# A change to a kernel

A Trainium2 kernel in raw Bass. Each change is traced through the code before it is run; then its result is given, and at the end why.

## The inputs

From the reference program:

~~~python
kernel_name = 'mk_gnn_resnorm_d4_gnn_r32_740c87'
~~~

The reference program's inputs, by name, type and shape:

~~~text
x: float32 [3125, 256]
src: int32 [53125]
dst: int32 [53125]
edge_weight: float32 [53125]
L0_gnn_W1l: float32 [512, 256]
L0_gnn_b1l: float32 [512]
L0_gnn_W1r: float32 [512, 256]
L0_gnn_W2l: float32 [256, 512]
L0_gnn_b2l: float32 [256]
L0_gnn_W2r: float32 [256, 512]
L1_gnn_Wn: float32 [3, 256, 256]
L1_gnn_bn: float32 [3, 256]
L1_gnn_Ws: float32 [3, 256, 256]
L1_gnn_bs: float32 [3, 256]
L2_gnn_W1: float32 [256, 256]
L2_gnn_W2: float32 [256, 256]
L2_gnn_b: float32 [256]
L3_gnn_W: float32 [256, 256]
L3_gnn_att_src: float32 [8, 32]
L3_gnn_att_dst: float32 [8, 32]
L3_gnn_bias: float32 [256]
L3_gnn_ln_gamma: float32 [256]
L3_gnn_ln_beta: float32 [256]
~~~

## The kernel

This version passes the check below. Parts that the changes do not touch are left out, as marked.

~~~python
from contextlib import ExitStack
import numpy as np
import concourse.bass as bass
from concourse import mybir
F32 = mybir.dt.float32
BF16 = mybir.dt.bfloat16
I32 = mybir.dt.int32
ALU = mybir.AluOpType
ACT = mybir.ActivationFunctionType
AX_X = mybir.AxisListType.X
P = 128
NODES = 3125
EDGES = 53125
DIM = 256
HIDDEN = 512
HOPS = 3
HEADS = 8
HEAD_DIM = DIM // HEADS
HEAD_ROW = HEAD_DIM + 1
ATT_ROW = HEADS * HEAD_ROW
NODE_TILES = -(-NODES // P)
PADDED_NODES = NODE_TILES * P
LAST_ROWS = NODES - (NODE_TILES - 1) * P
WINDOWED_NODES = PADDED_NODES + P
# ... lines 25 to 33 stand in the diff
PAD_NODE = PADDED_NODES - 1
RECORD = 4
BIG = 1.0e30
LN_EPS = 1e-5
K_IN = DIM // P
K_HID = HIDDEN // P
class Program:
    ENGINES = ("pe", "dve", "act", "pool", "sp")
    def __init__(self, nc, stack):
        self.nc, self.stack = nc, stack
        self.queue = {e: [] for e in self.ENGINES}
        self.done = {e: stack.enter_context(nc.semaphore(f"done_{e}")) for e in self.ENGINES}
        self.count = {}
    def sem(self, name):
        return self.stack.enter_context(self.nc.semaphore(name))
    def op(self, e, fn, *waits, sem=None, by=1):
        sem = self.done[e] if sem is None else sem
        self.count[sem.name] = self.count.get(sem.name, 0) + by
        waits = [w for w in waits if w is not None]
        def emit(eng):
            for s, v in waits:
                eng.wait_ge(s, v)
            fn(eng).then_inc(sem, by)
        self.queue[e].append(emit)
        return sem, self.count[sem.name]
    def dma(self, e, sem, out, in_, *waits):
        return self.op(e, lambda eng: eng.dma_start(out, in_), *waits, sem=sem, by=16)
    def last(self, e):
        return self.done[e], self.count.get(self.done[e].name, 0)
# ... lines 63 to 69 left out
def residual_gnn(nc, a, out):
    with ExitStack() as stack:
        pr = Program(nc, stack)
        def sb(name, shape, dt=F32):
            return stack.enter_context(nc.sbuf_tensor(name, shape, dt))
        x = sb("x_nodes", [P, NODE_TILES, DIM])
        xT = sb("x_features", [P, K_IN, PADDED_NODES])
        agg = sb("aggregate", [P, 3, WINDOWED_NODES])
        own = sb("own_term", [P, NODE_TILES, ATT_ROW])
        rows = sb("gathered_rows", [P, UNROLL, ATT_ROW])
        onehot = sb("edge_to_window", [P, UNROLL, P])
        src_lo_hot = sb("src_lo_onehot", [P, UNROLL, P], BF16)
        src_hi_hot = sb("src_hi_onehot", [P, UNROLL, 32], BF16)
        w_a = sb("weights_a", [P, 2048])
        w_b = sb("weights_b", [P, K_HID, 2 * DIM])
        w_c = sb("weights_c", [P, HOPS, 2, K_IN, DIM])
        hidden = sb("hidden", [P, 2 * K_HID * 512])
        tmp = sb("tmp", [P, 4, ATT_ROW])
        stage = tmp
        src = sb("src", [P, EDGE_TILES], I32)
        src_i = hidden[:, 0:EDGE_TILES].bitcast(I32)
        src_lo = sb("src_lo", [P, EDGE_TILES])
# ... lines 92 to 97 stand in the diff
        iota = sb("iota", [P, P])
        part_i = sb("partition_i", [P, 1], I32)
        part = sb("partition", [P, 1])
        ident = sb("identity", [P, P])
        ones = sb("ones", [P, P])
        zeros_b = sb("zeros_bf16", [P, P], BF16)
        b1 = sb("bias_hidden", [P, K_HID])
        brow = sb("bias_rows", [P, 8, DIM])
        B_HID2, B_HOP, B_L2, B_ATT, B_GAMMA, B_BETA = 0, 1, 4, 5, 6, 7
        att = sb("attention_vectors", [P, 2, DIM])
# ... lines 108 to 110 left out
        out_cnt = sb("out_count", [P, NODE_TILES])
# ... lines 112 to 117 left out
        rdeg = sb("inverse_root_degree", [P, NODE_TILES])
        sq = sb("squares", [P, NODE_TILES])
        late, at = w_c[:, :, :, :, :].rearrange("p a b c d -> p (a b c d)"), [0]
        def part_of_late(n, pattern, **dims):
            lo = at[0]
# ... lines 123 to 127 left out
        window = part_of_late(UNROLL * 2 * HEADS, "p (k h) -> p k h", h=2 * HEADS)
# ... lines 129 to 135 left out
        psum = [stack.enter_context(nc.psum_tensor(f"bank{i}", [P, 512], F32)) for i in range(8)]
        def dram(name, r, c):
            return nc.dram_tensor(name, (r, c), F32, kind="Internal").ap()
        t_u = dram("table_hidden", PADDED_NODES, DIM)
        t_x = [dram(f"table_hop{i}", PADDED_NODES, DIM) for i in range(HOPS)]
        t_g = dram("table_scaled", PADDED_NODES, DIM)
        t_h = dram("table_heads", PADDED_NODES, ATT_ROW)
        t_as = dram("table_a_src", PADDED_NODES, HEADS)
        t_am = dram("table_a_dst_max", WINDOWED_NODES, 2 * HEADS)
        t_sort = nc.dram_tensor("table_edges_by_src", (PADDED_EDGES, RECORD), I32, kind="Internal").ap()
        t_run = dram("table_running_max", P * EDGE_TILES, HEADS)
        s_row = [pr.sem(f"rows_landed{k}") for k in range(UNROLL)]
        s_hot = pr.sem("onehot_built")
        s_mm = pr.sem("tile_multiplied")
        s_acc = pr.sem("tile_accumulated")
        s_load = [pr.sem(f"load{k}") for k in range(3)]
        s_tab = pr.sem("table_written")
        s_out = pr.sem("output_written")
        passes = [0]
        def tile_rows(j):
            return LAST_ROWS if j == NODE_TILES - 1 else P
        turn, reader = [0], {}
        def bank():
            i = 4 + turn[0] % 4
            turn[0] += 1
            return i, psum[i], reader.get(i)
# ... lines 162 to 168 left out
        V = lambda fn, *w: pr.op("dve", fn, *w)
        A = lambda fn, *w: pr.op("act", fn, *w)
        T = lambda fn, *w: pr.op("pe", fn, *w)
        pr.op("pool", lambda e: e.iota(iota_i, [[1, P]], base=0, channel_multiplier=0))
        c_iota = pr.op("pool", lambda e: e.iota(part_i[:, :], [[0, 1]], base=0, channel_multiplier=1))
        l_edge = None
        for o, i in ((src[:, :], a["src_t"]), (dst[:, :], a["dst_t"]), (weight[:, :], a["w_t"]),
                     (base[:, :], a["dst_t"][0:1, :].broadcast_to([P, EDGE_TILES]))):
            l_edge = pr.dma("sp", s_load[0], o, i)
        l_x = pr.dma("act", s_load[1], x[:, :, :], a["x"].rearrange("(t p) d -> p t d", p=P))
        s_w = pr.sem("weights_loaded")
# ... lines 180 to 189 left out
        for r, n in ((B_HID2, "b2"), (B_L2, "l2b"), (B_ATT, "l3bias"), (B_GAMMA, "gamma"), (B_BETA, "beta")):
            W(brow[:, r, :], a[n].broadcast_to([P, DIM]))
        for h in range(HOPS):
            W(brow[:, B_HOP + h, :], a["bn"][h:h + 1, :].broadcast_to([P, DIM]))
            W(own[:, h, 0:DIM], a["bs"][h:h + 1, :].broadcast_to([P, DIM]))
        for r, n in enumerate(("att_src", "att_dst")):
            l_w = W(att[:, r, :], a[n].broadcast_to([P, DIM]))
        c1 = V(lambda e: e.tensor_copy(iota[:, :], iota_i), c_iota)
        c2 = V(lambda e: e.tensor_copy(part[:, :], part_i[:, :]))
        c_id = V(lambda e: e.tensor_scalar(ident[:, :], iota[:, :], part[:, 0:1], None, ALU.is_equal), c2)
# ... lines 200 to 214 stand in the diff
            for j in range(NODE_TILES):
                i, ps, freed = bank()
                t = read(j)
                T(lambda e, ps=ps, t=t: e.transpose(ps[:, 0:P], t[:, 0:P], ident[:, :]), freed, ready(j), c_id)
                m = T(lambda e, ps=ps, t=t: e.transpose(ps[:, P:2 * P], t[:, P:2 * P], ident[:, :]))
                tok = A(lambda e, ps=ps, j=j: e.copy(xT[:, :, j * P:(j + 1) * P],
# ... lines 221 to 233 stand in the diff
                for t in range(EDGE_TILES):
                    e.wait_ge(s_mm, mm0 + t - UNROLL + 1)
                    e.indirect_dma_start(out=rows[:, t % UNROLL, 0:width], out_offset=None, in_=table,
                                         in_offset=bass.IndirectOffsetOnAxis(ap=index[:, t:t + 1], axis=0)
                                         ).then_inc(s_row[t % UNROLL], 16)
# ... lines 239 to 289 stand in the diff
                                     start=False, stop=False, skip_group_check=True)
# ... lines 291 to 301 stand in the diff
            toks = []
            for j in range(NODE_TILES):
                t = load_y(j)
                b = V(lambda e, j=j: e.bn_stats(stats[:, j, :], x[:, j, :]), t)
                toks.append(V(lambda e, j=j: e.bn_aggr(mv[:, j, :], stats[:, j, :]), b))
            r = inverse_std(toks[-1])
            for j in range(NODE_TILES):
                o = V(lambda e, j=j: e.tensor_scalar(x[:, j, :], x[:, j, :], mv[:, j, 0:1], rstd[:, j:j + 1],
                                                     ALU.subtract, ALU.mult), r)
                finish(j, o)
        def inverse_std(ready):
# ... lines 313 to 321 stand in the diff
        unit = ones[0:1, 0:1]
        sc = V(lambda e: e.tensor_tensor_scan(cum, unit.broadcast_to([1, PADDED_NODES]), cnt[0:1, 0:PADDED_NODES],
                                              0.0, ALU.mult, ALU.add), pass_done, c_one)
        for j in range(NODE_TILES):
            T(lambda e, j=j, ps=ps: e.matmul(ps[:, j:j + 1], cnt[0:1, j * P:(j + 1) * P], ones[0:1, 0:1],
                                             start=True, stop=True), freed, sc)
            m = T(lambda e, j=j, ps=ps: e.matmul(ps[:, 32 + j:33 + j], cum[0:1, j * P:(j + 1) * P],
                                                 ones[0:1, 0:1], start=True, stop=True))
        V(lambda e, ps=ps: e.tensor_copy(ends[:, :], ps[:, 32:32 + NODE_TILES]), m)
        t1 = V(lambda e, ps=ps: e.tensor_copy(in_cnt[:, :], ps[:, 0:NODE_TILES]))
        reader[i] = t1
        t2 = V(lambda e: e.tensor_scalar(mask[:, :], in_cnt[:, :], 0.0, None, ALU.is_gt), t1)
        V(lambda e: e.tensor_scalar(maskb[:, :], mask[:, :], 1.0, BIG, ALU.subtract, ALU.mult), t2)
# ... lines 335 to 348 left out
        for c in range(nchunk):
# ... lines 350 to 352 left out
            for mt in range(K_HID):
                i, ps, freed = bank()
# ... lines 355 to 361 left out
                reader[i] = tok
                made.append(tok)
            for jj in range(wdt // P):
                j = n0 // P + jj
                i, ps, freed = bank()
                for mt in range(K_HID):
                    m = T(lambda e, ps=ps, c=c, mt=mt, jj=jj: e.matmul(ps[:, :], hid[:, c % 2, mt, jj * P:(jj + 1) * P],
                                                                       w_b[:, mt, :], start=(mt == 0), stop=(mt == K_HID - 1)),
                          freed if mt == 0 else None, made[-1])
                hid_read[c % 2] = m
                cp = A(lambda e, ps=ps, j=j: e.copy(stage[:, j % 4, 0:DIM], ps[:, 0:DIM]), m, staged.get(j % 4))
                reader[i] = V(lambda e, ps=ps, j=j: e.tensor_tensor(own[:, j, 0:DIM], own[:, j, 0:DIM], ps[:, DIM:2 * DIM],
                                                                    ALU.add), m, xb, cp)
# ... lines 375 to 386 stand in the diff
            m = T(lambda e, ps=ps, j=j: e.transpose(ps[:, P:2 * P], agg[:, 1, j * P:(j + 1) * P], ident[:, :]))
            reader[i] = V(lambda e, ps=ps, j=j: e.scalar_tensor_tensor(
                out=x[:, j, :], in0=ps[:, 0:DIM], scalar=rcnt[:, j:j + 1], in1=own[:, j, 0:DIM],
                op0=ALU.mult, op1=ALU.add), m)
            return reader[i]
        x_tok = {}
        def keep(j, tok):
            x_tok[j] = tok
        layer_norm(y0, keep)
        def write_table(tab, src_ap, tok, width=DIM):
            t = None
            for j in range(NODE_TILES):
                t = pr.dma("sp", s_tab, tab[j * P:(j + 1) * P, :], src_ap(j), tok(j))
            return t
        def own_product(weights, bias=None):
            tok = None
            for j in range(NODE_TILES):
                i, ps, freed = bank()
# ... lines 405 to 413 left out
        def sort_by_source():
# ... lines 415 to 417 left out
            i, ps, freed = bank()
            free = pr.last("pe")
            deg_row = None
            for j in range(NODE_TILES):
                i, ps, freed = bank()
# ... lines 423 to 428 left out
            i, ps, freed = bank()
# ... lines 430 to 441 left out
            srcf = window_f
# ... lines 443 to 449 left out
            s_sr = [pr.sem(f"src_row_landed{k}") for k in range(2)]
            s_moved = pr.sem("records_moved")
            ranks = small_sort[:, 1, :]
            pos_f = small_sort[:, 2, :]
            snap = [small_sort[:, 3, b * 32:b * 32 + NODE_TILES] for b in range(2)]
            counts = psum[7][:, 0:NODE_TILES]
            first = T(lambda e: e.matmul(counts, ident[:, :], start, start=True, stop=False, skip_group_check=True),
# ... lines 457 to 459 left out
            for g in range(TURNS):
                b = g % 2
                cols = slice(g * UNROLL, (g + 1) * UNROLL)
# ... lines 463 to 472 left out
                hot = V(lambda e, cols=cols: e.tensor_tensor(
# ... lines 474 to 481 left out
                i, ps, freed = ebank(g)
# ... lines 483 to 504 left out
                t = V(lambda e, pf=pf, hf=hf: e.scalar_tensor_tensor(out=pf, in0=hf, scalar=-float(P), in1=pf, op0=ALU.mult, op1=ALU.add), t)
                t = V(lambda e, pf=pf, hf=hf: e.scalar_tensor_tensor(out=pf, in0=pf, scalar=float(EDGE_TILES), in1=hf,
                                                                op0=ALU.mult, op1=ALU.add), t)
                prev_places = V(lambda e, pf=pf, place=place: e.tensor_copy(place, pf), t)
                def move(e, g=g, ready=prev_places):
                    e.wait_ge(*ready)
                    e.wait_ge(*rec_ok)
                    for t in range(g * UNROLL, (g + 1) * UNROLL):
                        e.indirect_dma_start(out=t_sort, out_offset=bass.IndirectOffsetOnAxis(ap=place_i[:, t:t + 1], axis=0),
                                             in_=rec[:, t, :], in_offset=None).then_inc(s_moved, 16)
                pr.queue["pool"].append(move)
            reader[7] = pr.last("act")
            s_back = pr.sem("sorted_records_loaded")
            back = pr.dma("sp", s_back, sorted_rec, t_sort.rearrange("(p t) r -> p (t r)", p=P), (s_moved, 16 * EDGE_TILES))
# ... lines 519 to 533 stand in the diff
        xt_ready = transposes(lambda j: x[:, j, :], lambda j: x_tok[j])
        w2 = w_a[:, 0:2 * K_IN * DIM].rearrange("p (s k n) -> p s k n", s=2, k=K_IN)
        w3 = w_a[:, 2 * K_IN * DIM:3 * K_IN * DIM].rearrange("p (k n) -> p k n", k=K_IN)
        free = pr.last("pe")
        s_w2 = pr.sem("late_weights_loaded")
        pr.dma("sp", s_w2, w2[:, 0, :, :], a["l2w1"].rearrange("(k p) n -> p k n", p=P), free)
        pr.dma("sp", s_w2, w2[:, 1, :, :], a["l2w2"].rearrange("(k p) n -> p k n", p=P))
        l_w2 = pr.dma("sp", s_w2, w3, a["l3w"].rearrange("(k p) n -> p k n", p=P))
# ... lines 542 to 548 stand in the diff
                    m = T(lambda e, ps=ps, j=j, k=k, hop=hop: e.matmul(ps[:, 0:DIM], agg[:, k, j * P:(j + 1) * P],
                                                              w_c[:, hop, 0, k, :], start=(k == 0), stop=(k == K_IN - 1)),
                          freed, pass_done)
                return i, ps, m
            if hop < HOPS - 1:
                toks = {}
                dmas = {}
                relu_read, elu_read = {}, {}
                for j in range(NODE_TILES):
                    i, ps, m = neighbours(j)
                    s = j % 4
                    h0 = V(lambda e, ps=ps, j=j: e.tensor_tensor(own[:, j, 0:DIM], ps[:, 0:DIM], own[:, j, 0:DIM], ALU.add), m)
                    reader[i] = h0
# ... lines 562 to 567 left out
                table = write_table(t_x[hop + 1], lambda j: own[:, j, 0:DIM], lambda j: toks[j])
                xt_ready = transposes(lambda j: own[:, j, :], lambda j: toks[j])
                pr.queue["dve"].append(lambda e, table=table: e.wait_ge(*table))
# ... lines 571 to 575 left out
        pr.queue["dve"].append(lambda e, table=table: e.wait_ge(*table))
        layer_norm(y1, keep)
        toks, g_dma = {}, {}
        for j in range(NODE_TILES):
# ... lines 580 to 582 left out
            staged[s] = pr.dma("sp", stage_sem(pr, s), t_g[j * P:(j + 1) * P, :], stage[:, s, 0:DIM], t)
        table = all_staged(pr, staged)
        xt_ready = transposes(lambda j: x[:, j, :], lambda j: x_tok[j])
        pr.queue["pe"].append(lambda e: e.wait_ge(*l_w2))
        own_ready = own_product(w2[:, 0, :, :])
        pass_done = edge_pass(t_g, table, by_dst)
# ... lines 589 to 591 left out
        for j in range(NODE_TILES):
            i, ps, freed = bank()
# ... lines 594 to 608 left out
        layer_norm(lambda j: V(lambda e, j=j: e.scalar_tensor_tensor(
            out=x[:, j, :], in0=own[:, j, 0:DIM], scalar=sq[:, j:j + 1], in1=x[:, j, :], op0=ALU.mult, op1=ALU.add), rn), keep)
        xt_ready = transposes(lambda j: x[:, j, :], lambda j: x_tok[j])
        heads = lambda ap: ap.rearrange("p (h c) -> p h c", h=HEADS)
        h_rows = own[:, :, :].rearrange("p t (h c) -> p t h c", h=HEADS)
        h1 = V(lambda e: e.memset(own[:, :, :], 1.0), pr.last("dve"))
        tok = None
        for j in range(NODE_TILES):
            i, ps, freed = bank()
            for k in range(K_IN):
                m = T(lambda e, ps=ps, j=j, k=k: e.matmul(ps[:, 0:DIM], xT[:, k, j * P:(j + 1) * P], w3[:, k, :],
                                                          start=(k == 0), stop=(k == K_IN - 1)), freed, xt_ready)
            cp = A(lambda e, ps=ps, j=j: e.copy(h_rows[:, j, :, 0:HEAD_DIM], heads(ps[:, 0:DIM])), m, h1)
            for r, dest in enumerate((a_src, a_dst)):
                t = V(lambda e, ps=ps, r=r: e.tensor_tensor(tmp[:, r, 0:DIM], ps[:, 0:DIM], att[:, r, :], ALU.mult), m, cp, tok)
# ... lines 624 to 629 stand in the diff
        p_edge = p_all
        s_gas = pr.sem("edge_a_src_landed")
        def gather_a_src(e):
            e.wait_ge(*w_as)
            for t in range(EDGE_TILES):
                e.indirect_dma_start(out=p_all[:, t * HEADS:(t + 1) * HEADS], out_offset=None, in_=t_as,
                                     in_offset=bass.IndirectOffsetOnAxis(ap=src[:, t:t + 1], axis=0)).then_inc(s_gas, 16)
        pr.queue["pool"].append(gather_a_src)
        g_as = (s_gas, 16 * EDGE_TILES)
        runs, seg, prev = agg[:, 0, :], agg[:, 1, :], agg[:, 2, :]
        seg_i, prev_i = seg.bitcast(I32), prev.bitcast(I32)
        s_seg = pr.sem("scan_dst_loaded")
        free = pr.last("pe")
# ... lines 643 to 651 left out
        got = None
        for k in range(SCAN_TILES):
            i, ps, freed = bank()
            m = T(lambda e, ps=ps, k=k: e.transpose(ps[:, 0:P], prev[:, k * P:(k + 1) * P], ident[:, :]), freed, by_step)
            got = V(lambda e, ps=ps, k=k: e.tensor_copy(runs[:, k * P:(k + 1) * P], ps[:, 0:P]), m)
# ... lines 657 to 659 left out
        i, ps, freed = bank()
        T(lambda e, ps=ps: e.transpose(ps[0:1, 0:P], prev[:, SCAN_LEN - 1:SCAN_LEN], ident[:, :]), freed, run1)
# ... lines 662 to 664 left out
        reader[i] = c
# ... lines 666 to 670 left out
        i, ps, freed = bank()
        m = T(lambda e, ps=ps: e.matmul(ps[:, 0:1], small[0:1, 3, :], ones[0:1, 0:1], start=True, stop=True), freed, c)
        c = V(lambda e, ps=ps: e.tensor_copy(small[:, 0, 1:2], ps[:, 0:1]), m)
        reader[i] = c
        run2 = V(lambda e: e.tensor_tensor_scan(prev, seg, runs, small[:, 0, 1:2], ALU.add, ALU.max), c)
        back = runs[:, :].rearrange("p (r k h) -> p k r h", r=SCAN_ROWS, k=SCAN_TILES)
        for k in range(SCAN_TILES):
            i, ps, freed = bank()
            m = T(lambda e, ps=ps, k=k: e.transpose(ps[:, 0:P], prev[:, k * P:(k + 1) * P], ident[:, :]), freed, run2)
            got = V(lambda e, ps=ps, k=k: e.tensor_copy(back[:, k, :, :], ps[:, 0:P].rearrange("p (r h) -> p r h", h=HEADS)), m)
            reader[i] = got
        w_run = pr.dma("sp", s_tab, t_run.rearrange("(p t) h -> p (t h)", p=P), runs, got)
# ... lines 683 to 693 left out
        s_last = pr.sem("segment_max_landed")
        def gather_last(e):
            e.wait_ge(*w_run)
            e.wait_ge(*last_row)
            for j in range(NODE_TILES):
                e.indirect_dma_start(out=mx[:, j * HEADS:(j + 1) * HEADS], out_offset=None, in_=t_run,
                                     in_offset=bass.IndirectOffsetOnAxis(ap=pos_i[:, j:j + 1], axis=0)).then_inc(s_last, 16)
        pr.queue["pool"].append(gather_last)
        g_last = (s_last, 16 * NODE_TILES)
        nh = [P, NODE_TILES, HEADS]
        ad3, m3 = am[:, 0:NODE_TILES, 0:HEADS], am[:, 0:NODE_TILES, HEADS:2 * HEADS]
        z3 = tmp[:, 1, 0:NODE_TILES * HEADS].rearrange("p (t h) -> p t h", h=HEADS)
        t = V(lambda e: e.memset(am[:, :, :], 0.0))
        t = V(lambda e: e.tensor_copy(ad3, a_dst[:, :, :]), t)
        t = V(lambda e: e.tensor_tensor(mx3, mx3, mask[:, :].unsqueeze(2).broadcast_to(nh), ALU.mult), g_last, t)
        t = V(lambda e: e.tensor_tensor(mx3, mx3, maskb[:, :].unsqueeze(2).broadcast_to(nh), ALU.add), t)
        t = V(lambda e: e.tensor_tensor(mx3, mx3, a_src[:, :, :], ALU.max), t)
        t = V(lambda e: e.tensor_tensor(mx3, mx3, a_dst[:, :, :], ALU.add), t)
        t = V(lambda e: e.scalar_tensor_tensor(out=m3, in0=mx3, scalar=0.2, in1=mx3, op0=ALU.mult, op1=ALU.max), t)
        u = V(lambda e: e.tensor_tensor(z3, a_src[:, :, :], a_dst[:, :, :], ALU.add), t)
        u = V(lambda e: e.scalar_tensor_tensor(out=z3, in0=z3, scalar=0.2, in1=z3, op0=ALU.mult, op1=ALU.max), u)
# ... lines 715 to 767 stand in the diff
                m = T(lambda e, ps=ps, j=j, c=c: e.transpose(ps[:, c * P:(c + 1) * P], agg[:, c, j * P:(j + 1) * P], ident[:, :]),
                      freed, pass_done)
            o = h_rows[:, j, :, :]
            of = own[:, j, :]
            s = j % 4
            t = V(lambda e, j=j, o=o: e.tensor_tensor(o, o, p_self[:, j, :].unsqueeze(2).broadcast_to([P, HEADS, HEAD_ROW]), ALU.mult),
                  ps_tok, w_h)
            V(lambda e, of=of, ps=ps: e.tensor_tensor(of[:, 0:DIM], of[:, 0:DIM], ps[:, 0:DIM], ALU.add), m, t)
            t = V(lambda e, of=of, ps=ps: e.tensor_tensor(of[:, DIM:ATT_ROW], of[:, DIM:ATT_ROW], ps[:, 3 * P - HEADS:3 * P], ALU.add))
            reader[i] = t
            t = V(lambda e, j=j, o=o: e.tensor_scalar(a_dst[:, j, :], o[:, :, HEAD_DIM], 1e-16, None, ALU.add), t)
            t = V(lambda e, j=j: e.reciprocal(a_dst[:, j, :], a_dst[:, j, :]), t)
# ... lines 780 to 798 left out
        for e in ("sp", "act"):
            pr.queue[e].append(lambda g: g.wait_ge(s_out, 16 * NODE_TILES))
        pr.queue["sp"].append(lambda g: g.wait_ge(s_tab, pr.count[s_tab.name]))
# ... lines 802 to 804 left out
def stage_sem(pr, k):
    key = (id(pr), k)
    if key not in STAGE_SEMS:
        STAGE_SEMS[key] = pr.sem(f"stage_written{k}")
# ... lines 809 to 811 left out
def all_staged(pr, staged):
    toks = list(staged.values())
    done = pr.done["sp"]
    pr.count[done.name] = pr.count.get(done.name, 0) + 1
    def emit(eng):
        for s, v in toks:
            eng.wait_ge(s, v)
        eng.sem_inc(done, 1)
    pr.queue["sp"].append(emit)
    return done, pr.count[done.name]
def kernel(**inputs):
# ... lines 823 to 833 left out
    src_run, dst_run = (np.full((1, PADDED_EDGES + 1), PAD_NODE, arr[n].dtype) for n in ("src", "dst"))
# ... lines 835 to 837 left out
    data = {
        "x": x_rows,
        "src_t": tiled(arr["src"], PAD_NODE),
        "dst_t": tiled(arr["dst"], PAD_NODE),
        "w_t": tiled(arr["edge_weight"], 0),
        "src_run": src_run, "dst_run": dst_run,
# ... lines 844 to 862 left out
~~~

## The check

Each version is built for the chip and then run in the instruction-level simulator with its race detector on. The run must end, and the outputs must be finite and agree with the reference within bounds. A version can fail by a data race, a semaphore race, a deadlock, NaN or inf, wrong values, a read of memory that it has not written, or a refusal by the build. The simulator fills memory that was never written with NaN and refuses most reads of bytes that still belong to an earlier tile.

## Change 1, to the kernel above

~~~diff
--- before.py
+++ after.py
@@ -25,9 +25,10 @@
 EDGE_TILES = 416
 PADDED_EDGES = EDGE_TILES * P
 UNROLL = 8
+GROUP = 4
+GROUPS = UNROLL // GROUP
 TURNS = EDGE_TILES // UNROLL
-LAG = 2
-PSUM_RING = 4
+CONTROL = UNROLL + GROUPS
 SCAN_ROWS = P // HEADS
 SCAN_TILES = EDGE_TILES // SCAN_ROWS
 SCAN_LEN = SCAN_TILES * P
@@ -92,6 +93,7 @@
         src_hi = sb("src_hi", [P, EDGE_TILES])
         dst = sb("dst", [P, EDGE_TILES], I32)
         base = sb("window_base", [P, EDGE_TILES], I32)
+        control_dst, control_src = (sb(f"control_by_{n}", [P, TURNS * CONTROL], I32) for n in ("dst", "src"))
         local = sb("dst_in_window", [P, EDGE_TILES])
         weight = sb("edge_weight", [P, EDGE_TILES])
         iota_i = hidden[:, EDGE_TILES:EDGE_TILES + P].bitcast(I32)
@@ -200,15 +202,33 @@
         c_one = V(lambda e: e.memset(ones[:, :], 1.0))
         c_zb = V(lambda e: e.memset(zeros_b[:, :], 0.0))
         V(lambda e: e.memset(eps[:, :], LN_EPS))
-        V(lambda e: e.tensor_tensor(local[:, :], dst[:, :], base[:, :], ALU.subtract), l_edge)
+        def place_windows(control, nodes, first, positions, ready):
+            by_group = [P, EDGE_TILES // GROUP, GROUP]
+            g3 = lambda ap: ap.rearrange("p (g k) -> p g k", k=GROUP)
+            head = g3(first)[:, :, 0:1]
+            wide, mixed = hidden[:, 0:EDGE_TILES // GROUP], hidden[:, P:P + EDGE_TILES]
+            n = EDGE_TILES // GROUP
+            t = V(lambda e: e.tensor_tensor(wide[:, 0:n - 1], g3(first)[:, 1:n, 0], g3(first)[:, 0:n - 1, 0], ALU.subtract), ready)
+            V(lambda e: e.tensor_scalar(wide[:, n - 1:n], g3(first)[:, n - 1, 0:1], -1.0, float(PAD_NODE), ALU.mult, ALU.add), ready)
+            t = V(lambda e: e.tensor_scalar(wide, wide, float(P), None, ALU.is_ge), pr.last("dve"))
+            t = V(lambda e: e.tensor_tensor(g3(mixed), g3(first), head.broadcast_to(by_group), ALU.subtract), t)
+            t = V(lambda e: e.tensor_tensor(g3(mixed), g3(mixed), wide.unsqueeze(2).broadcast_to(by_group), ALU.mult), t)
+            t = V(lambda e: e.tensor_tensor(g3(mixed), g3(mixed), head.broadcast_to(by_group), ALU.add), t)
+            c3 = control[:, :].rearrange("p (t c) -> p t c", c=CONTROL)
+            V(lambda e: e.tensor_tensor(positions, nodes, mixed, ALU.subtract), t)
+            V(lambda e: e.tensor_copy(c3[:, :, 0:UNROLL], mixed.rearrange("p (t k) -> p t k", k=UNROLL)), t)
+            return V(lambda e: e.tensor_copy(c3[:, :, UNROLL:CONTROL], wide.rearrange("p (t k) -> p t k", k=GROUPS)), t)
         s1 = V(lambda e: e.tensor_scalar(src_i, src[:, :], 7, None, ALU.arith_shift_right))
         s2 = V(lambda e: e.tensor_copy(src_hi[:, :], src_i), s1)
         V(lambda e: e.scalar_tensor_tensor(out=src_lo[:, :], in0=src_hi[:, :], scalar=-float(P), in1=src[:, :],
                                            op0=ALU.mult, op1=ALU.add), s2)
         c_edges = V(lambda e: e.tensor_tensor(brow[:, B_HOP:B_HOP + HOPS, :], brow[:, B_HOP:B_HOP + HOPS, :],
                                               own[:, 0:HOPS, 0:DIM], ALU.add), l_w)
+        base_f = hidden[:, 1024:1024 + EDGE_TILES]
+        bf = V(lambda e: e.tensor_copy(base_f, base[:, :]), l_edge)
+        c_edges = place_windows(control_dst, dst[:, :], base_f, local[:, :], bf)
         pr.queue["pe"].append(lambda e: e.sem_inc(s_mm, UNROLL))
-        pr.queue["dve"].append(lambda e: e.sem_inc(s_acc, PSUM_RING))
+        pr.queue["dve"].append(lambda e: e.sem_inc(s_acc, 2 * GROUP))
         def transposes(read, ready):
             tok = None
             free = pr.last("pe")
@@ -221,13 +241,14 @@
                                                      ps[:, 0:DIM].rearrange("p (k n) -> p k n", k=K_IN)), m, free)
                 reader[i] = tok
             return tok
-        def edge_pass(table, ready, edges, width=DIM, planes=K_IN, weighted=False, count_in=False, count_out=False,
+        def edge_pass(table, ready, edges, width=DIM, planes=K_IN, count_in=False, count_out=False,
                       attention=None):
-            index, local, base, weight = edges
+            index, position, weight, control = edges
             n = passes[0]
             passes[0] += 1
-            mm0, acc0, hot0 = UNROLL + n * EDGE_TILES, PSUM_RING + n * EDGE_TILES, n * EDGE_TILES
+            mm0, acc0, hot0 = UNROLL + n * EDGE_TILES, 2 * GROUP + n * EDGE_TILES, n * EDGE_TILES
             row0 = n * TURNS
+            att = attention
             def pool(e):
                 e.wait_ge(*ready)
                 e.wait_ge(*c_edges)
@@ -239,51 +260,82 @@
             pr.queue["pool"].append(pool)
             agg_read = pr.last("pe")
             zeroed = V(lambda e: e.memset(agg[:, 0:planes, :], 0.0), agg_read, c_edges)
-            if attention is not None:
-                pr.queue["dve"].append(lambda e: e.wait_ge(*attention))
+            def dve_turn(e, i, regs):
+                e.load(regs, control[0:1, bass.ds(i * CONTROL, CONTROL)])
+                at = [e.snap(r, min_val=0, max_val=PADDED_NODES) for r in regs[0:UNROLL]]
+                wide = [e.snap(r, min_val=0, max_val=1) for r in regs[UNROLL:CONTROL]]
+                ahead = att is not None and not (isinstance(i, int) and i == TURNS - 1)
+                if ahead:
+                    att.expand(e, i + 1)
+                for g in range(GROUPS):
+                    lo, hi = g * GROUP, (g + 1) * GROUP
+                    e.wait_ge(s_mm, i * UNROLL + (mm0 - UNROLL + hi))
+                    cols = bass.ds(i * UNROLL + lo, GROUP)
+                    if count_out:
+                        e.tensor_tensor(src_lo_hot[:, lo:hi, :], iota[:, :].unsqueeze(1).broadcast_to([P, GROUP, P]),
+                                        src_lo[:, cols].unsqueeze(2).broadcast_to([P, GROUP, P]), ALU.is_equal)
+                        e.tensor_tensor(src_hi_hot[:, lo:hi, 0:NODE_TILES],
+                                        iota[:, 0:NODE_TILES].unsqueeze(1).broadcast_to([P, GROUP, NODE_TILES]),
+                                        src_hi[:, cols].unsqueeze(2).broadcast_to([P, GROUP, NODE_TILES]),
+                                        ALU.is_equal).then_inc(s_hist, GROUP)
+                    if weight is not None:
+                        for k in range(lo, hi):
+                            col = bass.ds(i * UNROLL + k, 1)
+                            e.tensor_scalar(onehot[:, k, :], iota[:, :], position[:, col], weight[:, col],
+                                            ALU.is_equal, ALU.mult).then_inc(s_hot, 1)
+                        continue
+                    hot = e.tensor_tensor(onehot[:, lo:hi, :], iota[:, :].unsqueeze(1).broadcast_to([P, GROUP, P]),
+                                          position[:, cols].unsqueeze(2).broadcast_to([P, GROUP, P]), ALU.is_equal)
+                    if att is None:
+                        hot.then_inc(s_hot, GROUP)
+                    else:
+                        att.weigh(e, i, lo, hi, row0).then_inc(s_hot, GROUP)
+                if ahead:
+                    att.exponents(e, i + 1)
+                for g in range(GROUPS):
+                    def add(k, tiles):
+                        e.wait_ge(s_mm, i * UNROLL + (mm0 + k + tiles))
+                        e.wait_ge(s_acc, i * UNROLL + (acc0 + k))
+                        w = agg[:, 0:planes, bass.ds(at[k], P)]
+                        bank_of = 2 * g + (k % 2 if tiles == 1 else 0)
+                        s = psum[bank_of][:, 0:planes * P].rearrange("p (k n) -> p k n", k=planes)
+                        e.tensor_tensor(w, w, s, ALU.add).then_inc(s_acc, tiles)
+                    with e.If(wide[g]):
+                        for k in range(g * GROUP, (g + 1) * GROUP):
+                            add(k, 1)
+                    with e.Else():
+                        add(g * GROUP, GROUP)
             def dve(e):
-                regs = [e.alloc_register(f"window{n}_{k}") for k in range(UNROLL)]
+                regs = [e.alloc_register(f"control{n}_{k}") for k in range(CONTROL)]
                 e.wait_ge(*zeroed)
-                with e.Fori(0, TURNS) as i:
-                    e.load(regs, base[0:1, bass.ds(i * UNROLL, UNROLL)])
-                    at = [e.snap(r, min_val=0, max_val=PADDED_NODES) for r in regs]
-                    for k in range(UNROLL + LAG):
-                        if k < UNROLL:
-                            e.wait_ge(s_mm, i * UNROLL + (mm0 - UNROLL + k + 1))
-                            col = bass.ds(i * UNROLL + k, 1)
-                            if count_out:
-                                e.tensor_scalar(src_lo_hot[:, k, :], iota[:, :], src_lo[:, col], None, ALU.is_equal)
-                                e.tensor_scalar(src_hi_hot[:, k, 0:NODE_TILES], iota[:, 0:NODE_TILES],
-                                                src_hi[:, col], None, ALU.is_equal).then_inc(s_hist, 1)
-                            hot = (e.tensor_scalar(onehot[:, k, :], iota[:, :], local[:, col], weight[:, col],
-                                                   ALU.is_equal, ALU.mult) if weighted else
-                                   e.tensor_scalar(onehot[:, k, :], iota[:, :], local[:, col], None, ALU.is_equal))
-                            if attention is None:
-                                hot.then_inc(s_hot, 1)
-                            else:
-                                e.wait_ge(s_row[k], i * 16 + (16 * row0 + 16))
-                                g = rows[:, k, :].rearrange("p (h c) -> p h c", h=HEADS)
-                                p = p_edge[:, bass.ds((i * UNROLL + k) * HEADS, HEADS)]
-                                e.tensor_tensor(g, g, p.unsqueeze(2).broadcast_to([P, HEADS, HEAD_ROW]),
-                                                ALU.mult).then_inc(s_hot, 1)
-                        if k >= LAG:
-                            k2 = k - LAG
-                            e.wait_ge(s_mm, i * UNROLL + (mm0 + k2 + 1))
-                            e.wait_ge(s_acc, i * UNROLL + (acc0 + k2))
-                            w = agg[:, 0:planes, bass.ds(at[k2], P)]
-                            s = psum[k2 % PSUM_RING][:, 0:planes * P].rearrange("p (k n) -> p k n", k=planes)
-                            e.tensor_tensor(w, w, s, ALU.add).then_inc(s_acc, 1)
+                if att is None:
+                    with e.Fori(0, TURNS) as i:
+                        dve_turn(e, i, regs)
+                else:
+                    att.expand(e, 0)
+                    att.exponents(e, 0)
+                    with e.Fori(0, TURNS - 1) as i:
+                        dve_turn(e, i, regs)
+                    dve_turn(e, TURNS - 1, regs)
             pr.queue["dve"].append(dve)
             if count_out:
                 T(lambda e: e.matmul(psum[7][:, 0:NODE_TILES], zeros_b[:, :], zeros_b[:, 0:NODE_TILES], start=True,
                                      stop=False, skip_group_check=True), c_zb, reader.get(7))
-            def pe(e):
-                with e.Fori(0, TURNS) as i:
-                    for k in range(UNROLL):
+            def pe_turn(e, i, regs):
+                e.load(regs, control[0:1, bass.ds(i * CONTROL + UNROLL, GROUPS)])
+                wide = [e.snap(r, min_val=0, max_val=1) for r in regs]
+                if att is not None and not (isinstance(i, int) and i == TURNS - 1):
+                    att.multiply(e, i + 1)
+                for g in range(GROUPS):
+                    def multiply(k, alone):
                         e.wait_ge(s_hot, i * UNROLL + (hot0 + k + 1))
                         e.wait_ge(s_row[k], i * 16 + (16 * row0 + 16))
-                        e.wait_ge(s_acc, i * UNROLL + (acc0 - PSUM_RING + k + 1))
-                        ps = psum[k % PSUM_RING]
+                        first = k % GROUP == 0
+                        if first:
+                            e.wait_ge(s_acc, i * UNROLL + (acc0 + k - GROUP))
+                        elif alone and k % GROUP >= 2:
+                            e.wait_ge(s_acc, i * UNROLL + (acc0 + k - 1))
+                        ps = psum[2 * g + (k % 2 if alone else 0)]
                         if count_out:
                             e.wait_ge(s_hist, i * UNROLL + (k + 1))
                             e.matmul(psum[7][:, 0:NODE_TILES], src_lo_hot[:, k, :], src_hi_hot[:, k, 0:NODE_TILES],
@@ -291,11 +343,32 @@
                         cuts = [rows[:, k, 0:P], rows[:, k, P:2 * P]]
                         if count_in:
                             cuts.append(ones[:, :])
-                        if attention is not None:
+                        if att is not None:
                             cuts.append(rows[:, k, ATT_ROW - P:ATT_ROW])
                         for c, lhs in enumerate(cuts):
-                            m = e.matmul(ps[:, c * P:(c + 1) * P], lhs, onehot[:, k, :], start=True, stop=True)
+                            m = e.matmul(ps[:, c * P:(c + 1) * P], lhs, onehot[:, k, :],
+                                         start=(alone or first) and c == 0,
+                                         stop=(alone or k % GROUP == GROUP - 1) and c == len(cuts) - 1,
+                                         skip_group_check=True)
                         m.then_inc(s_mm, 1)
+                    tiles = range(g * GROUP, (g + 1) * GROUP)
+                    with e.If(wide[g]):
+                        for k in tiles:
+                            multiply(k, True)
+                    with e.Else():
+                        for k in tiles:
+                            multiply(k, False)
+            def pe(e):
+                regs = [e.alloc_register(f"wide{n}_{k}") for k in range(GROUPS)]
+                e.wait_ge(*c_edges)
+                if att is None:
+                    with e.Fori(0, TURNS) as i:
+                        pe_turn(e, i, regs)
+                else:
+                    att.multiply(e, 0)
+                    with e.Fori(0, TURNS - 1) as i:
+                        pe_turn(e, i, regs)
+                    pe_turn(e, TURNS - 1, regs)
             pr.queue["pe"].append(pe)
             return s_acc, acc0 + EDGE_TILES
         def layer_norm(load_y, finish, after=None):
@@ -313,9 +386,14 @@
             q = A(lambda e: e.activation(rstd[:, :], mv[:, :, 1], ACT.Sqrt, bias=eps[:, 0:1]), ready)
             return V(lambda e: e.reciprocal(rstd[:, :], rstd[:, :]), q)
         s_hist = pr.sem("src_onehot_built")
-        by_dst = (src, local, base, None)
+        by_dst = (src, local, None, control_dst)
         xt_ready = transposes(lambda j: x[:, j, :], lambda j: l_x)
-        pass_done = edge_pass(a["x"], l_edge, by_dst, planes=3, count_in=True)
+        pass_done = edge_pass(a["x"], l_edge, by_dst, planes=3, count_in=True, count_out=True)
+        deg_copied = V(lambda e: e.tensor_copy(out_cnt[:, :], psum[7][:, 0:NODE_TILES]), pass_done)
+        d1 = V(lambda e: e.tensor_scalar(rdeg[:, :], out_cnt[:, :], 1.0, None, ALU.max), deg_copied)
+        reader[7] = deg_copied
+        d2 = A(lambda e: e.activation(rdeg[:, :], rdeg[:, :], ACT.Sqrt), d1)
+        V(lambda e: e.reciprocal(rdeg[:, :], rdeg[:, :]), d2)
         cnt = agg[:, 2, :]
         cum = hidden[0:1, 0:PADDED_NODES]
         i, ps, freed = bank()
@@ -375,12 +453,7 @@
                 staged[j % 4] = wr = pr.dma("sp", stage_sem(pr, j % 4), t_u[j * P:(j + 1) * P, :],
                                             stage[:, j % 4, 0:DIM], cp)
         table = all_staged(pr, staged)
-        pass_done = edge_pass(t_u, table, by_dst, count_out=True)
-        deg_copied = V(lambda e: e.tensor_copy(out_cnt[:, :], psum[7][:, 0:NODE_TILES]), pass_done)
-        d1 = V(lambda e: e.tensor_scalar(rdeg[:, :], out_cnt[:, :], 1.0, None, ALU.max), deg_copied)
-        reader[7] = deg_copied
-        d2 = A(lambda e: e.activation(rdeg[:, :], rdeg[:, :], ACT.Sqrt), d1)
-        V(lambda e: e.reciprocal(rdeg[:, :], rdeg[:, :]), d2)
+        pass_done = edge_pass(t_u, table, by_dst)
         def y0(j):
             i, ps, freed = bank()
             T(lambda e, ps=ps, j=j: e.transpose(ps[:, 0:P], agg[:, 0, j * P:(j + 1) * P], ident[:, :]), freed, pass_done)
@@ -519,15 +592,16 @@
             sr3 = sorted_rec.rearrange("p (t r) -> p t r", r=RECORD)
             V(lambda e: e.tensor_copy(dst[:, :], sr3[:, :, 0]), back, prev_places)
             V(lambda e: e.tensor_copy(weight[:, :].bitcast(I32), sr3[:, :, 2]))
-            V(lambda e: e.tensor_copy(src_hi[:, :].bitcast(I32), sr3[:, :, 1]))
             t = V(lambda e: e.tensor_copy(srcf, sr3[:, :, 1]))
             i, ps, freed = bank()
             m = T(lambda e, ps=ps: e.matmul(ps[:, 0:EDGE_TILES], ones[0:1, :], srcf[0:1, :], start=True, stop=True), freed, t)
-            by_src_ok = V(lambda e, ps=ps: e.tensor_tensor(src_lo[:, :], srcf, ps[:, 0:EDGE_TILES], ALU.subtract), m)
-            reader[i] = by_src_ok
+            first = V(lambda e, ps=ps: e.tensor_copy(src_hi[:, :], ps[:, 0:EDGE_TILES]), m)
+            reader[i] = first
+            by_src_ok = place_windows(control_src, srcf, src_hi[:, :], src_lo[:, :], first)
+            pr.queue["pe"].append(lambda e: e.wait_ge(*by_src_ok))
             pr.queue["pool"].append(lambda e: e.wait_ge(*by_src_ok))
             pr.queue["dve"].append(lambda e: e.wait_ge(*by_src_ok))
-            return dst, src_lo, src_hi[:, :].bitcast(I32), weight
+            return dst, src_lo, weight, control_src
         def ebank(g):
             return bank3()
         table = write_table(t_x[0], lambda j: x[:, j, :], lambda j: x_tok[j])
@@ -542,7 +616,7 @@
         by_src = sort_by_source()
         for hop in range(HOPS):
             own_ready = own_product(w_c[:, hop, 1, :, :], B_HOP + hop)
-            pass_done = edge_pass(t_x[hop], table, by_src, weighted=True)
+            pass_done = edge_pass(t_x[hop], table, by_src)
             def neighbours(j, hop=hop):
                 i, ps, freed = bank()
                 for k in range(K_IN):
@@ -624,6 +698,7 @@
                 tok = V(lambda e, j=j, r=r, dest=dest: e.tensor_reduce(dest[:, j, :], heads(tmp[:, r, 0:DIM]), AX_X, ALU.add), t)
             reader[i] = t
         tok_h = cp
+        tok_h_pe = m
         w_h = write_table(t_h, lambda j: own[:, j, :], lambda j: tok_h)
         w_as = pr.dma("sp", s_tab, t_as.rearrange("(t p) h -> p t h", p=P), a_src[:, :, :], tok)
         p_all = hidden[:, 0:EDGE_TILES * HEADS]
@@ -715,53 +790,91 @@
         u = V(lambda e: e.tensor_tensor(z3, z3, m3, ALU.subtract), u)
         ps_tok = A(lambda e: e.activation(p_self[:, :, :], z3, ACT.Exp), u)
         w_am = pr.dma("sp", s_tab, t_am.rearrange("(t p) h -> p t h", p=P), am[:, :, :], t)
-        dst_row = rows[:, :, :].rearrange("p a b -> p (a b)")[:, 0:2 * UNROLL * P].bitcast(I32)
-        colid = src_hi
-        cid = V(lambda e: e.tensor_copy(colid[:, :], base[:, :]))
-        cid = V(lambda e: e.tensor_scalar(colid[:, :], colid[:, :], part[:, 0:1], None, ALU.add), cid)
-        s_dr = [pr.sem(f"dst_row_landed{k}") for k in range(2)]
-        s_win = [pr.sem(f"window_landed{k}") for k in range(UNROLL)]
-        s_exp = pr.sem("window_multiplied")
-        sp_regs = []
-        def win_regs(e):
-            sp_regs.extend(e.alloc_register(f"win{k}") for k in range(UNROLL))
+        xt_mem = xT[:, :, :].rearrange("p k n -> p (k n)")
+        hot_T = xt_mem[:, 0:UNROLL * P].rearrange("p (k n) -> p k n", n=P)
+        dst_row = xt_mem[:, UNROLL * P:2 * UNROLL * P].bitcast(I32)
+        node_at = src_hi
+        c3 = control_dst[:, :].rearrange("p (t c) -> p t c", c=CONTROL)
+        t = V(lambda e: e.tensor_copy(node_at[:, :].rearrange("p (t k) -> p t k", k=UNROLL), c3[:, :, 0:UNROLL]))
+        node_ok = V(lambda e: e.tensor_scalar(node_at[:, :], node_at[:, :], part[:, 0:1], None, ALU.add), t)
+        s_dst_row = pr.sem("dst_row_landed")
+        s_hot_T = pr.sem("transposed_onehot_built")
+        s_window = [pr.sem(f"window_landed{k}") for k in range(UNROLL)]
+        s_expanded = pr.sem("window_multiplied")
+        s_step = pr.sem("exponent_step")
+        s_z = pr.sem("exponents_made")
+        s_p = pr.sem("edge_weights_made")
+        bank_exp = psum[4]
+        pr.queue["pe"].append(lambda e: [e.wait_ge(*r) for r in reader.values()] and None)
+        seen = bank_exp[:, 0:UNROLL * 2 * HEADS].rearrange("p (t h) -> p t h", h=2 * HEADS)
+        class Attention:
+            def expand(self, e, j):
+                e.wait_ge(s_dst_row, j * 16 + 16)
+                if not (isinstance(j, int) and j == 0):
+                    e.wait_ge(s_expanded, j * UNROLL)
+                e.tensor_tensor(hot_T, dst_row.rearrange("p (k n) -> p k n", n=P),
+                                node_at[:, bass.ds(j * UNROLL, UNROLL)].unsqueeze(2).broadcast_to([P, UNROLL, P]),
+                                ALU.is_equal).then_inc(s_hot_T, 1)
+            def multiply(self, e, j):
+                e.wait_ge(s_hot_T, j + 1)
+                if not (isinstance(j, int) and j == 0):
+                    e.wait_ge(s_z, j)
+                for k in range(UNROLL):
+                    e.wait_ge(s_window[k], j * 16 + 16)
+                    e.matmul(bank_exp[:, k * 2 * HEADS:(k + 1) * 2 * HEADS], hot_T[:, k, :], window[:, k, :],
+                             start=True, stop=True).then_inc(s_expanded, 1)
+            def exponents(self, e, j):
+                z = p_all[:, bass.ds(j * (UNROLL * HEADS), UNROLL * HEADS)].rearrange("p (t h) -> p t h", h=HEADS)
+                e.wait_ge(s_expanded, j * UNROLL + UNROLL)
+                e.tensor_tensor(z, z, seen[:, :, 0:HEADS], ALU.add).then_inc(s_step, 1)
+                e.wait_ge(s_step, j * 3 + 1)
+                e.scalar_tensor_tensor(out=z, in0=z, scalar=0.2, in1=z, op0=ALU.mult, op1=ALU.max).then_inc(s_step, 1)
+                e.wait_ge(s_step, j * 3 + 2)
+                e.tensor_tensor(z, z, seen[:, :, HEADS:2 * HEADS], ALU.subtract).then_inc(s_step, 1)
+                e.wait_ge(s_step, j * 3 + 3)
+                e.tensor_scalar(z, z, 0.0, None, ALU.min).then_inc(s_z, 1)
+            def weigh(self, e, i, lo, hi, row0):
+                for k in range(lo, hi):
+                    e.wait_ge(s_row[k], i * 16 + (16 * row0 + 16))
+                e.wait_ge(s_p, i + 1)
+                n = (hi - lo) * HEADS
+                g = rows[:, lo:hi, :].rearrange("p k (h c) -> p (k h) c", c=HEAD_ROW)
+                p = p_all[:, bass.ds(i * (UNROLL * HEADS) + lo * HEADS, n)]
+                return e.tensor_tensor(g, g, p.unsqueeze(2).broadcast_to([P, n, HEAD_ROW]), ALU.mult)
+        def attention_sp(e):
+            regs = [e.alloc_register(f"window_row{k}") for k in range(UNROLL)]
             e.wait_ge(*w_am)
-        pr.queue["sp"].append(win_regs)
-        drow_tok, grp_mm, drow_free, grp_tok = {}, {}, {}, {}
-        for i in range(TURNS):
-            drow_tok[i] = pr.dma("act", s_dr[i % 2], dst_row[:, (i % 2) * UNROLL * P:(i % 2 + 1) * UNROLL * P],
-                                 a["dst_run"][0:1, 1 + i * UNROLL * P:1 + (i + 1) * UNROLL * P].broadcast_to([P, UNROLL * P]),
-                                 drow_free.get(i - 2), (s_mm, UNROLL + passes[0] * EDGE_TILES))
-            def windows(e, i=i):
-                e.load(sp_regs, base[0:1, i * UNROLL:(i + 1) * UNROLL])
-                at = [e.snap(r, min_val=0, max_val=PADDED_NODES) for r in sp_regs]
+            def windows(j):
+                e.load(regs, control_dst[0:1, bass.ds(j * CONTROL, UNROLL)])
+                at = [e.snap(r, min_val=0, max_val=PADDED_NODES) for r in regs]
                 for k in range(UNROLL):
-                    if i:
-                        e.wait_ge(s_exp, (i - 1) * UNROLL + k + 1)
-                    e.dma_start(window[:, k, :], t_am[bass.ds(at[k], P), :]).then_inc(s_win[k], 16)
-            pr.queue["sp"].append(windows)
-            bi, ps, freed = bank()
-            for k in range(UNROLL):
-                st = V(lambda e, i=i, k=k: e.tensor_scalar(onehot[:, k, :], dst_row[:, ((i % 2) * UNROLL + k) * P:((i % 2) * UNROLL + k + 1) * P],
-                                                           colid[:, i * UNROLL + k:i * UNROLL + k + 1], None, ALU.is_equal),
-                       drow_tok[i], (s_exp, (i - 1) * UNROLL + k + 1) if i else cid)
-                pr.op("pe", lambda e, ps=ps, k=k: e.matmul(ps[:, k * 2 * HEADS:(k + 1) * 2 * HEADS], onehot[:, k, :], window[:, k, :],
-                                                           start=True, stop=True), freed if k == 0 else None, st,
-                      (s_win[k], 16 * (i + 1)), sem=s_exp)
-            drow_free[i] = st
-            got = ps[:, 0:UNROLL * 2 * HEADS].rearrange("p (t h) -> p t h", h=2 * HEADS)
-            pe3 = p_all[:, i * UNROLL * HEADS:(i + 1) * UNROLL * HEADS].rearrange("p (t h) -> p t h", h=HEADS)
-            t = V(lambda e, pe3=pe3, got=got: e.tensor_tensor(pe3, pe3, got[:, :, 0:HEADS], ALU.add), (s_exp, (i + 1) * UNROLL), g_as)
-            t = V(lambda e, pe3=pe3: e.scalar_tensor_tensor(out=pe3, in0=pe3, scalar=0.2, in1=pe3, op0=ALU.mult, op1=ALU.max), t)
-            t = V(lambda e, pe3=pe3, got=got: e.tensor_tensor(pe3, pe3, got[:, :, HEADS:2 * HEADS], ALU.subtract), t)
-            reader[bi] = t
-            t = V(lambda e, pe3=pe3: e.tensor_scalar(pe3, pe3, 0.0, None, ALU.min), t)
-            exp_done = A(lambda e, pe3=pe3: e.activation(pe3, pe3, ACT.Exp), t)
-        pr.queue["pe"].append(lambda e: e.wait_ge(*exp_done))
-        pr.queue["dve"].append(lambda e: e.wait_ge(s_exp, EDGE_TILES))
-        pr.queue["dve"].append(lambda e: e.wait_ge(*w_run))
-        pr.queue["pool"].append(lambda e: e.wait_ge(*exp_done))
-        pass_done = edge_pass(t_h, w_h, by_dst, width=ATT_ROW, planes=3, attention=exp_done)
+                    if not (isinstance(j, int) and j == 0):
+                        e.wait_ge(s_expanded, j * UNROLL + (k + 1 - UNROLL))
+                    e.dma_start(window[:, k, :], t_am[bass.ds(at[k], P), :]).then_inc(s_window[k], 16)
+            windows(0)
+            with e.Fori(1, TURNS) as j:
+                windows(j)
+        def attention_act(e):
+            def load(j):
+                e.dma_start(dst_row, a["dst_run"][0:1, bass.ds(j * (UNROLL * P) + 1, UNROLL * P)]
+                            .broadcast_to([P, UNROLL * P])).then_inc(s_dst_row, 16)
+            def exp(j):
+                e.wait_ge(s_z, j + 1)
+                z = p_all[:, bass.ds(j * (UNROLL * HEADS), UNROLL * HEADS)]
+                e.activation(z, z, ACT.Exp).then_inc(s_p, 1)
+            e.wait_ge(*xt_free)
+            load(0)
+            with e.Fori(0, TURNS - 1) as j:
+                e.wait_ge(s_hot_T, j + 1)
+                load(j + 1)
+                exp(j)
+            exp(TURNS - 1)
+        xt_free = tok_h_pe
+        pr.queue["sp"].append(attention_sp)
+        pr.queue["act"].append(attention_act)
+        pr.queue["pe"].append(lambda e: e.wait_ge(*node_ok))
+        pr.queue["dve"].append(lambda e: (e.wait_ge(*node_ok), e.wait_ge(*w_run), e.wait_ge(*g_as)))
+        pass_done = edge_pass(t_h, w_h, by_dst, width=ATT_ROW, planes=3, attention=Attention())
         def attended(j):
             i, ps, freed = bank()
             for c in range(3):
~~~

### Trace

1. The diff, in order.
   - Constants: `LAG` and `PSUM_RING` go; `GROUP = 4`, `GROUPS = 2` and `CONTROL = 10` arrive.
   - New SBUF `control_dst` and `control_src`, [P, 520] int32 each.
   - `place_windows` writes `hidden`, `local` and control; `s_acc` now starts at 8.
   - `edge_pass`: banks 0 to 3 in two groups, `If`/`Else` on `wide[g]`, and an attention object.
   - The degree histogram (`psum[7]`, `s_hist`) moves to the first pass.
   - `sort_by_source` returns `dst, src_lo, weight, control_src`.
   - `tok_h_pe` is kept.
   - The attention block is rewritten: `hot_T` and `dst_row` in `xT`, `psum[4]`, new semaphores, SP and ACT loops, and a PE queue entry over `reader`.

2. `place_windows` at setup. `wide` is `hidden[:, 0:104]`, `mixed` is `hidden[:, 128:544]` and `base_f` is `hidden[:, 1024:1440]`. They overlap `src_i` (0:416) and `iota_i` (416:544). Could those still be needed? The first write waits on `bf`, a `done_dve` count that every earlier V operation must have reached, the readers `c1` and `s2` among them. The second write waits on `bf` too, and the later steps wait on `pr.last("dve")` or `t`. The returned token is the last of the chain, so `c_edges` covers control and `local`. Closed.

3. Window values. A group is narrow when the next group's first node is less than 128 above its own. With the edges in node order, its positions from `head` stay in 0..127. A wide group keeps each tile's own base. The last group compares with `PAD_NODE`. The column split 104 = 52 × 2 fits `c3[:, :, 8:10]`.

4. PSUM slots in `edge_pass`, n = 0, with `mm0 = acc0 = 8`. At turn 0 the PE waits s_acc ≥ 4 for k = 0 and ≥ 8 for k = 4; the initial 8 meets both. At turn 1, k = 0 waits ≥ 12, which means tiles 0 to 3 were added, and they were the last users of banks 0 and 1. Wide k = 2 waits ≥ `acc0 + 1`, the add of tile 0 from the same bank. At turn 51, k = 4 waits ≥ 416, so all of turn 50 has been added. The DVE adds by 1 or 4 and `s_acc` grows by 8 a turn either way. No bank is written while it is read.

5. Does accumulation over a narrow group keep all planes? `start` is set only for the first tile and c = 0. The Trainium skill's PSUM page states that such a matmul clears the written bits over the whole bank on the quadrants written, and that later matmuls overwrite where the bit is clear and add where it is set. Planes 1 and 2 thus overwrite on tile 0 and add on tiles 1 to 3. Closed.

6. Histogram. `s_hist` rises by 4 a group and the PE waits `i*8+k+1`. The opening zero matmul waits on `reader.get(7)`, taken while the program is built. `deg_copied` waits on the final `s_acc`, which follows every tile. `reader[7]` is set before the next `bank()`. Good.

7. Sort. `first` copies the broadcast bases into `src_hi`, then `place_windows` reuses `hidden` after a full DVE count. Where `srcf` lies is in omitted lines. PE, pool and DVE all wait on `by_src_ok`.

8. Attention handshakes, taken alone. `expand(0)` waits `s_dst_row` ≥ 16. ACT's `load(0)` waits on `tok_h_pe`, the last matmul that read `xT`, so overwriting `xT` is ordered. `multiply(0)` waits `s_hot_T` ≥ 1 and `s_window` ≥ 16. `exponents(0)` waits `s_expanded` ≥ 8, steps `s_step` through 1, 2, 3 and raises `s_z` to 1. ACT then makes `s_p` = 1, and `weigh` waits for that. At turn 0, `multiply(1)` waits `s_hot_T` ≥ 2 and `s_z` ≥ 1, and SP refills window k after `s_expanded` ≥ k + 1. The peeled last turn, 51, skips the next-turn work. This cycle can advance, provided the PE reaches `multiply(0)`.

9. What stands before it on the PE queue? `pr.queue["pe"].append(lambda e: [e.wait_ge(*r) for r in reader.values()] and None)`. It is meant to free `psum[4]` from earlier readers. At which moment is `reader` read? `op` only appends `emit` closures, and this entry is a lambda that needs an engine `e`. Its body runs when the queue is emitted, not at the append. Another line fits this: the old `sp_regs.extend` ran at emission. `reader` is one dict, mutated and never copied. Elsewhere `bank()` takes `reader.get(i)` eagerly; this line does not.

10. What does the dict hold at emission? After the attention `edge_pass`, `attended(j)` takes a bank and sets `reader[i] = t`, with t a DVE operation that adds the transposed `agg`. With 25 node tiles turning through banks 4 to 7, all four entries are replaced by tokens from after the attention pass. The call sites of `attended` are in omitted lines, but the final rows of `own` are normalised only there. One call is enough to put a late token in.

11. Follow the wait. The entry on the PE becomes `wait_ge(done_dve, N)` with N the count of an `attended` operation. That operation stands right behind one that waits on m, a PE transpose queued after this entry, and it lies behind the DVE's attention pass. The DVE in `exponents(0)` waits `s_expanded` ≥ 8, raised only by `multiply(0)`, which is behind the PE's wait. PE waits for DVE, and DVE waits for PE. No schedule avoids it, since each queue runs in order. ACT stops in `exp(0)` on `s_z`, SP in `windows(1)` on `s_expanded`, and pool in its gather on `s_mm`.

12. Remaining places. Eight `start=True` products in `psum[4]` use disjoint columns and do not accumulate. `node_at` reuses `src_hi`, which `sort_by_source` no longer returns. Seven passes now allocate ten DVE registers each instead of eight; the Trainium skill does not say what the limit is.

13. Weighing. The group scheme, its banks and its counts hold on the printed lines. The late reading of `reader` makes the PE wait for work that depends on itself, on every schedule, before the attention pass begins. The register count is only a possible build matter. The forecast is a hang at the start of the last pass.

Verdict before the run: it deadlocks (chance of passing: 6 in 100).

### Result

The version read memory that it had not written, or went out of bounds.

~~~text
RuntimeError: Attempt to read data for sbuf tensor src (id: 19) accessed memory that's uninitialized
~~~

## Trying a fix

The message names a read of unwritten bytes in `src`. `src` is filled by the first DMA counted in `l_edge`. The change deleted the DVE's `local` subtraction, whose `l_edge` wait also covered everything behind it on that queue. Now `s1`, reading `src[:, :]`, carries no wait, and `bf`, the first wait on `l_edge`, comes three operations later. The load may still be in flight when `s1` runs. A repair must put that wait in front of the first reader; on `s1` it also covers `s2`, the `src_lo` line and `place_windows`. One further missing order is mended: as steps 9 to 11 find, the PE entry reads `reader` at emission, so its tokens must be captured when it is appended.

~~~diff
--- before.py
+++ after.py
@@ -219,5 +219,5 @@
             V(lambda e: e.tensor_copy(c3[:, :, 0:UNROLL], mixed.rearrange("p (t k) -> p t k", k=UNROLL)), t)
             return V(lambda e: e.tensor_copy(c3[:, :, UNROLL:CONTROL], wide.rearrange("p (t k) -> p t k", k=GROUPS)), t)
-        s1 = V(lambda e: e.tensor_scalar(src_i, src[:, :], 7, None, ALU.arith_shift_right))
+        s1 = V(lambda e: e.tensor_scalar(src_i, src[:, :], 7, None, ALU.arith_shift_right), l_edge)
         s2 = V(lambda e: e.tensor_copy(src_hi[:, :], src_i), s1)
         V(lambda e: e.scalar_tensor_tensor(out=src_lo[:, :], in0=src_hi[:, :], scalar=-float(P), in1=src[:, :],
@@ -806,5 +806,5 @@
         s_p = pr.sem("edge_weights_made")
         bank_exp = psum[4]
-        pr.queue["pe"].append(lambda e: [e.wait_ge(*r) for r in reader.values()] and None)
+        pr.queue["pe"].append(lambda e, held=list(reader.values()): [e.wait_ge(*r) for r in held] and None)
         seen = bank_exp[:, 0:UNROLL * 2 * HEADS].rearrange("p (t h) -> p t h", h=2 * HEADS)
         class Attention:
~~~

`s1` now waits for all four edge loads, and the queue order covers the reads behind it. The captured list holds only tokens from operations built earlier, so the PE reaches `multiply(0)` and the handshakes advance. No count or space changes. The remaining risk is a fault that the early stop hid: the place of `srcf` against `hidden` in `sort_by_source`, or an order in the attention loops. A pass is more likely than not. Chance of passing: 70 in 100.

The patched version passed the check.

The pass bears out the two edits together; neither ran alone, no run showed the hang, and the patched version was not run on a chip. It cures the fault and gives up no part of the change. `held` waits on more banks than `psum[4]` needs, and the `l_edge` on `bf` is now redundant. "Three operations later" is false: `bf` is the fourth operation after `s1`. "One further missing order" is also false: the edit to the PE entry adds no order, but changes which tokens the PE waits for, so that none belongs to later work.

## Why change 1 failed

The rule comes from the Trainium skill's DMA page: data has landed only once the full semaphore increment has arrived. A chip could be harmed too: if `src` has not landed when `s1` reads it, stale bytes give a wrong `src_hi` and `src_lo`, hence a wrong out-degree histogram.

The trace in hindsight. Step 2 missed the fault. It listed `src_i` and named `s2` only as a reader of `hidden`, and did not ask what orders the read of `src[:, :]` in `s1`. Neither it nor step 1 mentions the removed `local` line or the `l_edge` that ends it, though the diff prints both. Step 2 also counts `base_f` among the overlapping ranges, but its columns 1024:1440 overlap neither `src_i` nor `iota_i`; that slip is harmless.

The pool engine's gather was safe, since it waits on `ready`, which is `l_edge` in the first pass.

The hang of steps 9 to 11 is likely real, but the failing run stopped long before it. It rests in part on left-out lines: those that emit the queues and those that call `attended`. Step 13 ranked that hang first although setup comes before it.

The counts in step 4 recount correctly. The pass also settles the doubt in step 12 about the registers: the patched version allocates the same ones and builds.

To carry over. When an instruction that carries a wait is removed or moved down its queue, check every instruction behind its old place, and every instruction on another engine that waits for one of these, that needs the same work done and has no other wait that covers it.
